# A change to a kernel

A Trainium2 kernel in raw Bass. Each change is traced through the code before it is run; then its result is given, and at the end why.

## The inputs

From the reference program:

~~~python
kernel_name = 'mk_prb_d4_jaxref_r4_5b6fe6'
~~~

The reference program's inputs, by name, type and shape:

~~~text
L0_attn_x: float32 [8, 512, 256]
L0_attn_Wq: float32 [256, 256]
L0_attn_bq: float32 [256]
L0_attn_Wk: float32 [256, 256]
L0_attn_bk: float32 [256]
L0_attn_Wv: float32 [256, 256]
L0_attn_bv: float32 [256]
L0_attn_Wo: float32 [256, 256]
L0_attn_bo: float32 [256]
L0_attn_J_attn: float32 [16, 16, 16]
L0_attn_lambda_attn: float32 []
L0_ffn_W1: float32 [1024, 256]
L0_ffn_b1: float32 [1024]
L0_ffn_W2: float32 [256, 1024]
L0_ffn_b2: float32 [256]
L0_ffn_scale: float32 []
L1_attn_Wq: float32 [256, 256]
L1_attn_Wk: float32 [256, 64]
L1_attn_Wv: float32 [256, 64]
L1_attn_Wo: float32 [256, 256]
L1_ffn_slot_init: float32 [64, 256]
L1_ffn_slot_scale: float32 [64, 1]
L1_ffn_w1: float32 [128, 512]
L1_ffn_b1: float32 [128]
L1_ffn_w2: float32 [64, 128]
L1_ffn_b2: float32 [64]
L1_ffn_gru_wih: float32 [768, 256]
L1_ffn_gru_whh: float32 [768, 256]
L1_ffn_gru_bih: float32 [768]
L1_ffn_gru_bhh: float32 [768]
L1_ffn_wv: float32 [256, 256]
L1_ffn_bv: float32 [256]
L1_ffn_wo: float32 [256, 256]
L1_ffn_bo: float32 [256]
L1_ffn_tau: float32 [1]
L2_attn_W_in: float32 [256, 1024]
L2_attn_conv_w: float32 [512, 1, 4]
L2_attn_W_x: float32 [512, 32]
L2_attn_W_dt: float32 [16, 512]
L2_attn_b_dt: float32 [512]
L2_attn_W_Bp: float32 [16, 512]
L2_attn_D_param: float32 [512]
L2_attn_W_out: float32 [512, 256]
L2_ffn_Wg: float32 [256, 8]
L2_ffn_W1: float32 [8, 256, 352]
L2_ffn_W2: float32 [8, 256, 352]
L2_ffn_W3: float32 [8, 352, 256]
L2_ffn_Ws1: float32 [256, 704]
L2_ffn_Ws2: float32 [256, 704]
L2_ffn_Ws3: float32 [704, 256]
L3_attn_Wq: float32 [256, 256]
L3_attn_Wk: float32 [256, 256]
L3_attn_Wv: float32 [256, 256]
L3_attn_Wo: float32 [256, 256]
L3_ffn_ln_gamma: float32 [256]
L3_ffn_ln_beta: float32 [256]
L3_ffn_fc1_q: int32 [256, 1024]
L3_ffn_fc1_scales: float32 [2, 1024]
L3_ffn_fc1_bias: float32 [1024]
L3_ffn_fc2_q: int32 [1024, 256]
L3_ffn_fc2_scales: float32 [8, 256]
L3_ffn_fc2_bias: float32 [256]
~~~

## The kernel

This version passes the check below. Parts that the changes do not touch are left out, as marked.

~~~python
from contextlib import ExitStack
import concourse.bass as bass
from concourse import mybir
F32 = mybir.dt.float32
BF16 = mybir.dt.bfloat16
F32R = mybir.dt.float32r
I32 = mybir.dt.int32
U32 = mybir.dt.uint32
ACT = mybir.ActivationFunctionType
ALU = mybir.AluOpType
AX = mybir.AxisListType.X
P = 128
BATCH, SEQ, DIM = 8, 512, 256
# ... lines 14 to 16 left out
GROUPS, GH = 4, 4
# ... lines 18 to 39 left out
    def at(self, l, it, k=0):
# ... lines 41 to 63 left out
        self.l, self.it, self.count = l, it, 0
# ... lines 65 to 97 left out
def e_uses(g, first=0, last=TT):
    return [(("E", g, kt, hp), "act") for kt in range(first, last) for hp in range(2)]
# ... lines 100 to 137 left out
def e3_uses(g, first=0, last=GH):
    return [(("E", g, h), "act") for h in range(first, last)]
# ... lines 140 to 144 left out
def build(nc, d, out):
    ctx = ExitStack()
    with ctx:
        def sb(name, shape, dt=F32, stack=ctx):
            return stack.enter_context(nc.sbuf_tensor(name, shape, dt))
        def ps(name, n=512, dt=F32):
            return ctx.enter_context(nc.psum_tensor(name, [P, n], dt))
        def sem(name):
            return ctx.enter_context(nc.semaphore(name))
# ... lines 154 to 299 left out
        def pe_project(pe, l, it, name, weight, m, width=P, rhs=None, offset=0):
# ... lines 301 to 303 left out
            for k in range(KT):
                ins = nc.tensor.matmul(sc.tile(l, name)[0:width, :], weight[:, k, m * P + offset:m * P + offset + width],
# ... lines 306 to 316 left out
        def pe_scores(pe, l, it, g, i, q, k):
            name = ("S", g, i)
            h, qt = i // TT, i % TT
# ... lines 320 to 323 left out
            nc.tensor.matmul(sc.tile(l, name)[:], q(g, h)[:, qt * P:(qt + 1) * P].bitcast(F32R), k(g, h).bitcast(F32R),
                             start=True, stop=True).then_inc(sc.full.sem, 1)
        def pe_max_rows(pe, l, it, g):
# ... lines 327 to 329 left out
            for qt in range(TT):
                ins = nc.tensor.transpose(bank_m[0:8, qt * P:(qt + 1) * P],
                                          msplit[:, g % 2, qt, :, :].rearrange("p a h -> p (a h)"), ident[:])
# ... lines 333 to 347 left out
        def pe_weigh_values(pe, l, it, g, kt, kv=lambda g, h: GH * g + h):
# ... lines 349 to 359 left out
        def pe0(pe, it):
# ... lines 361 to 413 left out
            for g in range(GROUPS):
                for kt in range(TT):
                    at = S3_AT if g == 1 else S_AT
                    half = (at[kt] + at[kt + 1]) // 2
                    def maxima(first, last):
                        if g + 2 < GROUPS:
                            for i in range(first, last):
# ... lines 421 to 446 left out
        def pe_weigh(pe, l, it, n, kv=lambda g, h: GH * g + h):
# ... lines 448 to 487 left out
        def act_exp(act, l, it, g, kt, hp, n=2 * SEQ):
# ... lines 489 to 529 left out
        def dve_split(dve, l, it, step, i, src, scale, ready, n=P):
# ... lines 531 to 537 left out
        def dve_values(dve, l, it, bias, n=NH):
# ... lines 539 to 547 left out
        def dve_max(dve, l, it, step, g, i):
            name = ("S", g, i)
            h, qt = i // TT, i % TT
            dve.wait_ge(*sc.filled(l, it, name))
            nc.vector.tensor_reduce(nmax[:, g % 2, qt, h:h + 1], sc.tile(l, name)[:], AX, ALU.max,
# ... lines 553 to 575 left out
        def dve0(dve, it, step):
# ... lines 577 to 602 left out
            for g in range(GROUPS):
                at = S3_AT if g == 1 else S_AT
                for n, (first, last) in enumerate(((0, at[2]), (at[2], at[3]), (at[3], 16))):
                    if g + 2 < GROUPS:
                        for i in range(first, last):
# ... lines 608 to 654 left out
        def sp_stack(sp, l, it, g, side, tile, size, width, heads):
            src = parts_dram[side, 0:2 * size, :].rearrange("(a e h) n -> (a e) h n", a=2, e=width)
            for first, n, at in ((0, 2, 0), (0, 1, 2)) if side == 0 else ((0, 1, 0), (0, 2, 1)):
                sp.dma_start(tile[at * width:(at + n) * width], src[first * width:(first + n) * width, heads])\
# ... lines 659 to 676 left out
        def sp_rounds(sp, l, it, stores, stack, q_rows):
            front, back = FRONT[l], BACK[l]
            if back:
                sp_load_next(sp, l, it)
                sp_max_rows(sp, l, it, 1, q_rows)
                sp_max_rows(sp, l, it, 2, q_rows)
            if front:
                for g in range(GROUPS):
                    sp.wait_ge(*stack_loaded[g].at(l, it))
                    fence(sp)
                for i, where in enumerate(stores):
                    sp_store_parts(sp, l, it, i, where)
                for i in range(2):
                    sp.wait_ge(*parts_stored[i].at(l, it, 16 * 2))
                    fence(sp)
                stack(0)
            if back:
                sp_max_rows(sp, l, it, 3, q_rows)
            if front:
                stack(1)
            if back:
                sp_gather_heads(sp, l, it, 0)
                sp_gather_heads(sp, l, it, 1)
            if front:
                stack(2)
                sp_max_rows(sp, l, it, 0, q_rows)
            if back:
                sp_gather_heads(sp, l, it, 2)
            if front:
                stack(3)
            if back:
                sp_gather_heads(sp, l, it, 3)
                sp_store_out(sp, l, it)
        def sp0(sp, it):
            l = ALL0
            for j, first in enumerate((1, 2, 9, 10)):
# ... lines 713 to 718 left out
                sp.dma_start(rows[:, j, :], xn[first:first + 7:2, 0, 0:DIM]).then_inc(rows_loaded.sem, 16)
# ... lines 720 to 723 left out
            def stack(g):
# ... lines 725 to 734 left out
            for g in range(3):
                stack(g)
# ... lines 737 to 740 left out
            stack(3)
# ... lines 742 to 875 left out
        def pe1(pe, l, it):
# ... lines 877 to 901 left out
            for g in range(GROUPS):
                for kt in range(TT):
                    def maxima(first, last):
                        if back if g < 2 else front:
                            for i in range(first, last):
# ... lines 907 to 1027 left out
        def dve1(dve, l, it, step):
# ... lines 1029 to 1105 left out
            def maxima(g, first, last):
                for i in range(first, last):
# ... lines 1108 to 1125 left out
                maxima(3, 8, 12)
                dve_normalise_heads(dve, l, it, 0)
                maxima(3, 12, 16)
            if front:
                weigh_slots()
            if back:
                update_slots()
            for g in range(2):
                for first, last in ((0, 8), (8, 12), (12, 16)):
                    if front:
                        maxima(g, first, last)
                    if back and first == 0:
                        dve_invert_sums(dve, l, it, g + 1)
                    if back and first == 8:
                        dve_normalise_heads(dve, l, it, g + 1)
            if back:
                dve_invert_sums(dve, l, it, GROUPS - 1)
                dve_normalise_heads(dve, l, it, GROUPS - 1)
                dve_add_out(dve, l, it)
            step.end()
        def pool1(pool, l, it, step):
            step.begin(l, it)
            if BACK[l]:
                ln_rsqrt(pool, l, it, step, 1)
                pool_residual(pool, l, it, step)
            step.end()
        def sp1(sp, l, it):
            def stack(g):
                if BACK[l]:
                    sp.wait_ge(*st.filled(l, it, ("E", g, TT - 1, 1)))
                heads = slice(GH * g, GH * g + GH)
                sp_stack(sp, l, it, g, 0, q_1[:, g, :, :], DIM, HD, heads)
                sp_stack(sp, l, it, g, 1, k_1[:, g:g + 1, :], 64, HD, slice(g, g + 1))
            sp_rounds(sp, l, it, [(i // 2, (i % 2) * (P if i < 2 else 32), DIM if i < 2 else 64, P if i < 2 else 32)
                                  for i in range(4)], stack, lambda g: q_1[96:98, g, :, :])
        full.close()
        l3 = ExitStack()
        raw = ExitStack()
        fc1_q = sb("fc1_q", [P, KT * 1024], I32, raw)
        fc1_s = sb("fc1_s", [P, KT * 1024], F32, raw)
        fc2_q = sb("fc2_q", [P, 8 * DIM], I32, raw)
        fc2_s = sb("fc2_s", [P, 8 * DIM], F32, raw)
        raw.close()
        q_3 = sb("q_3", [P, GROUPS, GH, SEQ], F32, l3)
        k_3 = sb("k_3", [P, GROUPS, GH, SEQ], F32, l3)
        src3 = sb("src3", [P, 4, SEQ], F32, l3)
        wq3 = sb("wq3", [P, KT, DIM], F32, l3)
        wk3 = sb("wk3", [P, KT, DIM], F32, l3)
        wv3 = sb("wv3", [P, KT, DIM], F32, l3)
        wo3 = sb("wo3", [P, KT, DIM], F32, l3)
        mask_q = sb("mask_q", [P, 3, DIM], BF16, l3)
        mask_k = sb("mask_k", [P, 2, DIM], BF16, l3)
        gamma = sb("gamma", [P, KT], F32, l3)
        beta = sb("beta", [P, KT], F32, l3)
        hn = sb("hn", [P, TT, DIM], F32, l3)
        hT = sb("hT", [P, KT, SEQ], F32, l3)
        stats3 = sb("stats3", [P, TT, 6], F32, l3)
        mv3 = sb("mv3", [P, TT, 2], F32, l3)
        veps3 = sb("veps3", [P, TT], F32, l3)
        rstd3 = sb("rstd3", [P, TT], F32, l3)
        fc1 = sb("fc1", [P, KT, 1024], F32, l3)
        fc2 = sb("fc2", [P, 8, DIM], F32, l3)
        fc1_b = sb("fc1_b", [P, 8], F32, l3)
        probs3 = sb("probs3", [P, 2, GH * BAND], F32, l3)
        hid3 = sb("hid3", [P, 8, SEQ], F32, l3)
        l3.close()
        attn.close()
        loads3 = [(wq3, d["wq3"]), (wk3, d["wk3"]), (wv3, d["wv3"]), (mask_q, d["mask_q"]), (mask_k, d["mask_k"]),
                  (gamma, d["gamma"]), (beta, d["beta"]), (fc1_q, d["fc1_q"]), (fc1_s, bc("fc1_s", KT * 1024)),
                  (fc1_b, d["fc1_b"]), (fc2_q, d["fc2_q"]), (fc2_s, bc("fc2_s", 8 * DIM)), (wo3, d["wo3"])]
        loaded3 = sem("loaded3")
        N3 = 16 * (len(loads3) + 1)
        dve_set3, pool_set3 = sem("dve_set3"), sem("pool_set3")
        moments3 = sig("moments3", [0, 0, 0, TT], "vector")
        rstd3_ready = sig("rstd3_ready", [0, 0, 0, 1], "gpsimd")
        hn_ready = sig("hn_ready", [0, 0, 0, TT], "vector")
        def sp_setup3(sp):
            sp.wait_ge(*y_stored.at(PRE3, 0))
            for dst, src in loads3:
                sp.dma_start(dst[:], src).then_inc(loaded3, 16)
# ... lines 1206 to 1218 stand in the diff
            nc.gpsimd.tensor_scalar(bias_bc[:, 0, :], bias_bc[:, 0, :], 0.5, None, ALU.mult).then_inc(pool_set3, 1)
        def pe3(pe, l, it):
            front, back = FRONT[l], BACK[l]
            def hidden(i):
                if i == 0:
                    pe.wait_ge(*done(st, l, it, "T2"))
                pe_project(pe, l, it, ("H", i), fc1, i, P, hT)
            def scores(g, i):
                h, j = i // 2, i % 2
                name = ("S", g, i)
                if i == 0:
                    pe.wait_ge(*stack_ready(l, it, g))
                for s in sc.vacated(l, it, name):
                    pe.wait_ge(*s)
                tile = sc.tile(l, name)
                nc.tensor.matmul(tile[:], ident_bf[:], mask_q[:, j:j + 2, :].rearrange("p a n -> p (a n)"),
                                 start=True, stop=False)
                for n in range(2):
# ... lines 1237 to 1244 stand in the diff
                if h == 0:
                    pe.wait_ge(*max_rows_loaded(l, it, g))
                for s in st.vacated(l, it, name):
                    pe.wait_ge(*s)
                tile = st.tile(l, name)
                mask = mask_k[:, :, :].rearrange("p a n -> p (a n)")
                for j in range(2):
                    n = SEQ - P * j
# ... lines 1253 to 1260 stand in the diff
                for s in pu.vacated(l, it, ("U", g)):
                    pe.wait_ge(*s)
                for qt in range(TT):
                    for kt in range(max(0, qt - 1), qt + 1):
                        for h in range(GH):
                            at = kt * DIM + (qt - kt) * P
                            ins = nc.tensor.matmul(bank_u[32 * h:32 * h + 32, qt * P:(qt + 1) * P],
                                                   vext[:, kt, GH * g + h, :], probs3[:, g % 2, h * BAND + at:h * BAND + at + P],
                                                   start=(kt == max(0, qt - 1)), stop=(kt == qt))
                ins.then_inc(pv_done.sem, 1)
            if back:
                pe_values(pe, l, it, wv3)
                for s in st.vacated(l, it, "T2"):
                    pe.wait_ge(*s)
                pe.wait_ge(*hn_ready.at(l, it, TT))
                for f in range(KT):
                    for t in range(TT):
                        ins = nc.tensor.transpose(st.tile(l, "T2")[:, f * SEQ + t * P:f * SEQ + (t + 1) * P],
                                                  hn[:, t, f * P:(f + 1) * P], ident[:])
                ins.then_inc(st.full.sem, 1)
                for i in range(4):
                    hidden(i)
            for g in range(GROUPS):
                for h in range(GH):
                    if back:
                        scores_t(g, h)
                        if h == 0 and g < GROUPS - 1:
                            pe_max_rows(pe, l, it, g + 1)
                    if back if g < 2 else front:
                        for i in range(2):
                            scores((g + 2) % GROUPS, 2 * h + i)
                    if back and h == 0 and g:
                        weigh(g - 1)
                    if back and g and h == 1:
                        pe_turn_sums(pe, l, it, g - 1)
                    if back and g and h == 2:
                        pe_spread_sums(pe, l, it, g - 1)
                    if front and h == 1 and g == 3:
                        pe_max_rows(pe, l, it, 0)
                if front and g == 0:
                    pe_transpose_xn(pe, l, it)
                    pe.wait_ge(*done(st, l, it, "T"))
                    pe_project(pe, l, it, "Q0", wq3, 0)
                    pe_project(pe, l, it, "K0", wk3, 0)
                    pe_project(pe, l, it, "Q1", wq3, 1)
                    pe_project(pe, l, it, "K1", wk3, 1)
                if back and g == 1:
                    for i in range(4, 8):
                        hidden(i)
            if back:
                for s in st.vacated(l, it, "OUT"):
                    pe.wait_ge(*s)
                pe.wait_ge(*done(sc, l, it, ("H", 7)))
                for t in range(TT):
                    for i in range(8):
                        nc.tensor.matmul(st.tile(l, "OUT")[:, t * DIM:(t + 1) * DIM], hid3[:, i, t * P:(t + 1) * P],
                                         fc2[:, i, :], start=(i == 0 and t % 2 == 0), stop=False)
                    if t == 0:
                        weigh(GROUPS - 1)
                    if t == 1:
                        pe_turn_sums(pe, l, it, GROUPS - 1)
                    if t == 2:
                        pe_spread_sums(pe, l, it, GROUPS - 1)
                pe_out_heads(pe, l, it, wo3)
        def act3(act, l, it, step):
            front, back = FRONT[l], BACK[l]
            step.begin(l, it)
            def hidden(i):
                act.wait_ge(*sc.filled(l, it, ("H", i)))
                nc.scalar.activation(hid3[:, i, :], sc.tile(l, ("H", i))[:], ACT.Silu,
                                     bias=fc1_b[:, i:i + 1]).then_inc(sc.free["act"].sem, 1)
            if back:
                act.wait_ge(*st.filled(l, it, "T2"))
                for f in range(KT):
                    ins = nc.scalar.activation(hT[:, f, :], st.tile(l, "T2")[:, f * SEQ:(f + 1) * SEQ], ACT.Identity,
                                               bias=beta[:, f:f + 1], scale=gamma[:, f:f + 1])
                ins.then_inc(st.free["act"].sem, 1)
                for i in range(4):
                    hidden(i)
            for g in range(GROUPS):
# ... lines 1341 to 1350 left out
                        if h == 0 and g:
                            act_copy_sums(act, l, it, g - 1)
                    if front and h == 1 and g == 3:
                        act_max_rows(act, l, it, 0)
                if front and g == 0:
                    act_copy_xnT(act, l, it)
                    for i, name in enumerate(("Q0", "K0", "Q1", "K1")):
                        act.wait_ge(*sc.filled(l, it, name))
                        if i == 0:
                            act.wait_ge(*split.at(l, it))
                        nc.scalar.activation(src3[:, i, :], sc.tile(l, name)[:], ACT.Copy).then_inc(sc.free["act"].sem, 1)
                if back and g == 1:
                    for i in range(4, 8):
                        hidden(i)
            if back:
                act_copy_sums(act, l, it, GROUPS - 1)
            step.end()
        def dve3(dve, l, it, step):
            front, back = FRONT[l], BACK[l]
            step.begin(l, it)
            def maxima(g, first, last):
                for i in range(first, last):
                    h, j = i // 2, i % 2
                    dve.wait_ge(*sc.filled(l, it, ("S", g, i)))
                    nc.vector.tensor_reduce(nmax[:, g % 2, 2 * j:2 * j + 2, h],
                                            sc.tile(l, ("S", g, i))[:, :].rearrange("p (a n) -> p a n", a=2), AX, ALU.max,
                                            negate=True).then_inc(sc.free["dve"].sem, 1)
                if last == 8:
                    dve_split_max(dve, l, it, step, g, ("S", g, 7))
            if back:
                dve.wait_ge(*xn_ready.at(l, it))
                for t in range(TT):
                    step.mark(nc.vector.bn_stats(stats3[:, t, :], xn[:, t, 0:DIM]))
                step.wait()
                fence(dve)
                for t in range(TT):
                    nc.vector.bn_aggr(mv3[:, t, :], stats3[:, t, :]).then_inc(moments3.sem, 1)
                dve_values(dve, l, it, None)
                dve.wait_ge(*rstd3_ready.at(l, it, 1))
                for t in range(TT):
                    nc.vector.tensor_scalar(hn[:, t, :], xn[:, t, 0:DIM], mv3[:, t, 0:1], rstd3[:, t:t + 1],
                                            ALU.subtract, ALU.mult).then_inc(hn_ready.sem, 1)
                ln_stats(dve, l, it, step, 1)
                maxima(2, 0, 4)
                dve.wait_ge(*xres_ready.at(l, it, 1))
                ln_normalise(dve, l, it, 1)
                maxima(2, 4, 8)
            if front:
                for i, name in enumerate(("Q0", "K0", "Q1", "K1")):
                    dve_split(dve, l, it, step, i, src3[:, i, :], 1.0 if i % 2 else 0.25, done(sc, l, it, name))
            for g, part in ((3, back), (0, front), (1, front)):
                for first, last in ((0, 4), (4, 6), (6, 8)):
                    if part:
                        maxima(g, first, last)
                    if back and first == 0:
                        dve_invert_sums(dve, l, it, (g + 1) % GROUPS)
                    if back and first == 4:
                        dve_normalise_heads(dve, l, it, (g + 1) % GROUPS)
            if back:
                dve_invert_sums(dve, l, it, GROUPS - 1)
                dve_normalise_heads(dve, l, it, GROUPS - 1)
                dve_add_out(dve, l, it)
            step.end()
        def pool3(pool, l, it, step):
            step.begin(l, it)
            if BACK[l]:
                pool.wait_ge(*moments3.at(l, it, TT))
                fence(pool)
                step.mark(nc.gpsimd.tensor_scalar(veps3[:], mv3[:, :, 1], EPS, None, ALU.add))
                step.wait()
                nc.gpsimd.tensor_tensor(rstd3[:], veps3[:], mhalf[:], ALU.pow).then_inc(rstd3_ready.sem, 1)
                ln_rsqrt(pool, l, it, step, 1)
                pool.wait_ge(*xres_loaded.at(l, it, 16))
                step.mark(nc.gpsimd.tensor_tensor(xres[:], xres[:], bias_bc[:, 0:1, :].to_broadcast([P, TT, DIM]), ALU.add))
                step.wait()
                nc.gpsimd.tensor_tensor(xres[:], xres[:], xn[:, :, 0:DIM], ALU.add).then_inc(xres_ready.sem, 1)
            step.end()
        def sp3(sp, l, it):
            def stack(g):
                if BACK[l]:
# ... lines 1431 to 1437 stand in the diff
        wx = sb("wx", [P, CT, 48], F32, l2)
        wx_raw = sb("wx_raw", [P, CT, 32], F32, l2)
        wdb = sb("wdb", [48, SEQ], F32, l2)
        bdt = sb("bdt", [P, CT], F32, l2)
        dpar = sb("dpar", [P, CT], F32, l2)
        wout = sb("wout", [P, CT, DIM], F32, l2)
        wg = sb("wg", [P, KT, 8], F32, l2)
        prio = sb("prio", [P, 8], F32, l2)
        moe_a = sb("moe_a", [P, NE, KT, 352], F32, l2)
        moe_b = sb("moe_b", [P, NE, KT, 352], F32, l2)
        moe_c = sb("moe_c", [P, NE, 3, DIM], F32, l2)
        xc = sb("xc", [P, CT, SEQ + 3], F32, l2)
        cv = sb("cv", [P, CT, SEQ], F32, l2)
        u = sb("u", [P, CT, SEQ], F32, l2)
        sz = sb("sz", [P, CT, SEQ], F32, l2)
        xp = sb("xp", [48, SEQ], F32, l2)
        dtb = sb("dtb", [P, CT, SEQ], F32, l2)
        ub = sb("ub", [P, CT, SEQ], F32, l2)
        sil = sb("sil", [P, 2, SEQ], F32, l2)
        hm = sb("hm", [P, 2, 3, SEQ], F32, l2)
        rl = sb("rl", [P, TT, 8], F32, l2)
        hot = sb("hot", [P, 2, TT, 8], F32, l2)
        tmp8 = sb("tmp8", [P, 2, TT, 8], F32, l2)
        vtop = sb("vtop", [P, 8, TT], F32, l2)
        wtok = sb("wtok", [P, TT, 8], F32, l2)
        l2.close()
        loads2 = [(win, d["win"]), (wg, d["wg"]), (prio, bc("prio", 8)), (conv, d["conv"]), (wx_raw, d["wx"]),
                  (bdt, d["bdt"]), (dpar, d["dpar"])]
        loaded2, loaded2b, dve_set2 = sem("loaded2"), sem("loaded2b"), sem("dve_set2")
        N2 = 16 * len(loads2)
        moe_loaded = [sem(f"moe_loaded{e}") for e in range(NE)]
        cv_ready = sig("cv_ready", [0, 0, CT, 0], "vector")
        u_ready = sig("u_ready", [0, 0, CT, 0], "scalar")
        dt_raw = sig("dt_raw", [0, 0, CT, 0], "vector")
        dt_ready = sig("dt_ready", [0, 0, CT, 0], "scalar")
        gap_ready = sig("gap_ready", [0, 0, 1, 0], "vector")
        gap_exp = sig("gap_exp", [0, 0, 1, 0], "scalar")
        hm_ready = sig("hm_ready", [0, 0, 3 * NE, 0], "vector")
        y_ready = sig("y_ready", [0, 0, 1, 0], "vector")
        def sp_setup2(sp):
            sp.wait_ge(*y_stored.at(ALL2, 0))
            for dst, src in loads2:
                sp.dma_start(dst[:], src).then_inc(loaded2, 16)
            for e in (8, 9, 0):
                for dst, name in ((moe_a, "moe_a"), (moe_b, "moe_b"), (moe_c, "moe_c")):
                    sp.dma_start(dst[:, e], d[name][:, e]).then_inc(moe_loaded[e], 16)
            sp.dma_start(wdb[0:16, :], d["wdt"]).then_inc(loaded2b, 16)
            sp.dma_start(wdb[32:48, :], d["wbp"]).then_inc(loaded2b, 16)
            sp.dma_start(wout[:], d["wout"]).then_inc(loaded2b, 16)
            for e in range(1, 8):
                for dst, name in ((moe_a, "moe_a"), (moe_b, "moe_b"), (moe_c, "moe_c")):
                    sp.dma_start(dst[:, e], d[name][:, e]).then_inc(moe_loaded[e], 16)
        def dve_setup2(dve):
            dve.wait_ge(loaded2, N2)
            nc.vector.memset(xc[:, :, 0:3], 0.0).then_inc(dve_set2, 1)
            nc.vector.memset(wx[:, :, 16:32], 0.0).then_inc(dve_set2, 1)
            nc.vector.tensor_copy(wx[:, :, 0:16], wx_raw[:, :, 0:16]).then_inc(dve_set2, 1)
            nc.vector.tensor_copy(wx[:, :, 32:48], wx_raw[:, :, 16:32]).then_inc(dve_set2, 1)
        def pe2(pe, it):
            l = ALL2
            pe_transpose_xn(pe, l, it)
            pe.wait_ge(*done(st, l, it, "T"))
            for s in sc.vacated(l, it, "R"):
                pe.wait_ge(*s)
            for t in range(TT):
                for k in range(KT):
                    ins = nc.tensor.matmul(sc.tile(l, "R")[:, t * 8:t * 8 + 8], xnT[:, k, t * P:(t + 1) * P], wg[:, k, :],
                                           start=(k == 0), stop=(k == 1))
            ins.then_inc(sc.full.sem, 1)
            for c in range(CT):
                pe_project(pe, l, it, ("XC", c), win, c)
            for c in range(CT):
                pe_project(pe, l, it, ("Z", c), win, CT + c)
            def expert_in(e):
                pe.wait_ge(moe_loaded[e], 48)
                for i, (at, n) in enumerate(HT):
                    pe_project(pe, l, it, ("A", e, i), moe_a[:, e], 0, n, None, at)
                    pe_project(pe, l, it, ("B", e, i), moe_b[:, e], 0, n, None, at)
            def expert_out(e, order):
                for s in st.vacated(l, it, ("Y", e)):
# ... lines 1518 to 1729 left out
            sp.dma_start(dst, xres[:]).then_inc(y_stored.sem, 16)
        loads0 = [(ident, d["ident"]), (wq0, d["wq0"]), (wk0, d["wk0"]), (wv0, d["wv0"]), (bq0, d["bq0"]), (bk0, d["bk0"]),
                  (vbias, bc("bv0", DIM)), (w1, d["w1"]), (j_rows, d["j0"]), (same_head, d["same_head"]),
                  (lam, bc("lam0", 1)), (lscale, bc("scale0", 1, 4)), (b10, d["b10"]), (w2, d["w2"]), (wo0, d["wo0"])]
        N0 = 16 * (len(loads0) + 2)
        @block.sync
        def _(sp):
            open_signals(sp, "sync")
            sp.dma_start(xl[:], x_tok[0]).then_inc(x_loaded.sem, 16)
            for dst, src in loads0:
                sp.dma_start(dst[:], src).then_inc(consts, 16)
            sp.dma_start(bias_bc[:, 0, :], bc("bo0", DIM)).then_inc(consts, 16)
            sp.dma_start(bias_bc[:, 1, :], bc("b20", DIM)).then_inc(consts, 16)
            with sp.Fori(0, BATCH) as it:
                sp0(sp, it)
            sp_setup1(sp)
            sp1(sp, PRE1, 0)
            with sp.Fori(0, BATCH - 1) as it:
                sp1(sp, MAIN1, it)
            sp1(sp, POST1, 0)
            sp_setup2(sp)
            with sp.Fori(0, BATCH) as it:
                sp2(sp, it)
            sp_setup3(sp)
            sp3(sp, PRE3, 0)
            with sp.Fori(0, BATCH - 1) as it:
                sp3(sp, MAIN3, it)
            sp3(sp, POST3, 0)
            sp.wait_ge(y_stored.sem, y_stored.start + 16 * BATCH * LAYERS)
        @block.gpsimd
        def _(pool):
            open_signals(pool, "gpsimd")
            step = Chain(pool, sem("pool_step"), spread([1, 1, 1, 3]), 2)
            nc.gpsimd.memset(mhalf[:], -0.5).then_inc(step.sig.sem, 1)
            pool.wait_ge(step.sig.sem, 1)
            pool.wait_ge(ln_moments.sem, TT)
            fence(pool)
            nc.gpsimd.tensor_scalar(veps[:], mv[:, :, 1], EPS, None, ALU.add).then_inc(step.sig.sem, 1)
            pool.wait_ge(step.sig.sem, 2)
            nc.gpsimd.tensor_tensor(rstd[:], veps[:], mhalf[:], ALU.pow).then_inc(ln_rstd.sem, 1)
            pool.wait_ge(consts, N0)
            nc.gpsimd.memset(xn[:, :, DIM:DIM + 1], 1.0).then_inc(pool_setup, 1)
            nc.gpsimd.memset(vext[:, :, :, HD:32], 1.0).then_inc(pool_setup, 1)
            nc.gpsimd.tensor_tensor(bias_bc[:, 0, :], bias_bc[:, 0, :], bias_bc[:, 1, :], ALU.add).then_inc(pool_setup, 1)
            pool.wait_ge(dve_setup, 6)
            pool.wait_ge(pool_setup, 3)
            with pool.Fori(0, BATCH) as it:
                pool0(pool, it, step)
            pool.wait_ge(loaded1, N1)
            pool.wait_ge(dve_pre1, 11)
            pool1(pool, PRE1, 0, step)
            with pool.Fori(0, BATCH - 1) as it:
                pool1(pool, MAIN1, it, step)
            pool1(pool, POST1, 0, step)
            pool.wait_ge(loaded2, N2)
            with pool.Fori(0, BATCH) as it:
                pool2(pool, it, step)
            pool_setup3(pool)
            pool.wait_ge(pool_set3, 2)
            pool3(pool, PRE3, 0, step)
            with pool.Fori(0, BATCH - 1) as it:
                pool3(pool, MAIN3, it, step)
            pool3(pool, POST3, 0, step)
        @block.scalar
        def _(act):
            open_signals(act, "scalar")
            step = Chain(act, sem("act_step"), spread([0, 0, 4, 0]))
            act.sem_inc(step.sig.sem, 1)
            act.dma_start(xs[0:BATCH, :, :], d["x"]).then_inc(xs_copied, 16)
            act.dma_start(xs[BATCH * LAYERS, :, :], d["x"][0]).then_inc(xs_copied, 16)
            act.wait_ge(dve_setup, 6)
            act.wait_ge(pool_setup, 3)
            with act.Fori(0, BATCH) as it:
                act0(act, it, step)
            act.wait_ge(dve_set1, 5)
            act.wait_ge(dve_pre1, 11)
            act1(act, PRE1, 0, step)
            with act.Fori(0, BATCH - 1) as it:
                act1(act, MAIN1, it, step)
            act1(act, POST1, 0, step)
# ... lines 1810 to 1816 stand in the diff
            act3(act, POST3, 0, step)
        @block.vector
        def _(dve):
            open_signals(dve, "vector")
            step = Chain(dve, sem("dve_step"), spread(STEPS_DVE), TT)
            dve.wait_ge(x_loaded.sem, 16)
            for t in range(TT):
                nc.vector.bn_stats(stats[:, t, :], xl[:, t, :]).then_inc(step.sig.sem, 1)
            dve.wait_ge(step.sig.sem, TT)
            fence(dve)
            for t in range(TT):
                nc.vector.bn_aggr(mv[:, t, :], stats[:, t, :]).then_inc(ln_moments.sem, 1)
            ln_normalise(dve, 0, 0, 0)
            dve.wait_ge(consts, N0)
            nc.vector.tensor_copy(ident_bf[:], ident[:]).then_inc(dve_setup, 1)
            nc.vector.memset(k_a[96:98, :, :, :], 1.0).then_inc(dve_setup, 1)
            nc.vector.tensor_scalar(lmask[:], ident[0:4, 0:4], lscale[:, 0:1], None, ALU.mult).then_inc(dve_setup, 1)
            nc.vector.tensor_scalar(same_head[:], same_head[:], lam[:, 0:1], None, ALU.mult).then_inc(dve_setup, 1)
            dve.wait_ge(dve_setup, 4)
            for k in range(KT):
                nc.vector.tensor_tensor(jbd[:, k, :, :], j_rows[:, k, :, None].to_broadcast([P, HD, NH]),
                                        same_head[:, None, :].to_broadcast([P, HD, NH]), ALU.mult).then_inc(dve_setup, 1)
            dve.wait_ge(pool_setup, 3)
            with dve.Fori(0, BATCH) as it:
                dve0(dve, it, step)
            dve_setup1(dve)
            dve1(dve, PRE1, 0, step)
            with dve.Fori(0, BATCH - 1) as it:
                dve1(dve, MAIN1, it, step)
            dve1(dve, POST1, 0, step)
            dve_setup2(dve)
            dve.wait_ge(dve_set2, 4)
            with dve.Fori(0, BATCH) as it:
                dve2(dve, it, step)
            dve_setup3(dve)
            dve.wait_ge(pool_set3, 2)
            dve3(dve, PRE3, 0, step)
            with dve.Fori(0, BATCH - 1) as it:
                dve3(dve, MAIN3, it, step)
            dve3(dve, POST3, 0, step)
        @block.tensor
        def _(pe):
            open_signals(pe, "tensor")
            pe.wait_ge(dve_setup, 6)
            pe.wait_ge(pool_setup, 3)
            with pe.Fori(0, BATCH) as it:
                pe0(pe, it)
            pe_setup1(pe)
            pe.wait_ge(dve_set1, 5)
            pe.wait_ge(dve_pre1, 11)
            pe1(pe, PRE1, 0)
            with pe.Fori(0, BATCH - 1) as it:
                pe1(pe, MAIN1, it)
            pe1(pe, POST1, 0)
# ... lines 1871 to 1877 stand in the diff
                pe3(pe, MAIN3, it)
            pe3(pe, POST3, 0)
def kernel(**inputs):
    import numpy as np
    from concourse import bacc
    from concourse.bass_utils import run_bass_kernel_spmd
    def arr(name):
        return np.ascontiguousarray(inputs[name])
    def by_rows(w):
        return np.ascontiguousarray(w.reshape(-1, P, w.shape[-1]).transpose(1, 0, 2))
    def columns(b):
        return np.ascontiguousarray(b.reshape(-1, P).T)
    def dim_major(w):
        return w.reshape(NH, HD, *w.shape[1:]).swapaxes(0, 1).reshape(w.shape)
    a = {
        "x": arr("L0_attn_x"),
        "ident": np.eye(P, dtype=np.float32),
        "wq0": by_rows(dim_major(arr("L0_attn_Wq")).T),
        "wk0": by_rows(dim_major(arr("L0_attn_Wk")).T),
        "wv0": by_rows(arr("L0_attn_Wv").T),
        "wo0": by_rows(arr("L0_attn_Wo").T),
        "bq0": columns(dim_major(arr("L0_attn_bq"))),
        "bk0": columns(dim_major(arr("L0_attn_bk"))),
        "bv0": arr("L0_attn_bv"),
        "bo0": arr("L0_attn_bo"),
        "j0": by_rows(arr("L0_attn_J_attn").swapaxes(0, 1).reshape(DIM, HD)),
        "same_head": np.tile(np.eye(NH, dtype=np.float32), (P // NH, 1)),
        "lam0": arr("L0_attn_lambda_attn").reshape(1),
        "w1": by_rows(arr("L0_ffn_W1").T),
        "b10": columns(arr("L0_ffn_b1")),
        "w2": by_rows(arr("L0_ffn_W2").T),
        "b20": arr("L0_ffn_b2"),
        "scale0": arr("L0_ffn_scale").reshape(1),
    }
    def even_odd(w, heads):
        return w.reshape(DIM, heads, HD // 2, 2).transpose(0, 3, 2, 1).reshape(DIM, heads * HD)
    inverse = (1.0 / 10000.0 ** (np.arange(0, DIM, 2, dtype=np.float32) / np.float32(DIM))).astype(np.float32)
    angle = np.arange(SEQ, dtype=np.float32)[:, None] * inverse[None, :]
    angle_q = angle.reshape(SEQ, NH, HD // 2).transpose(2, 1, 0).reshape(P, SEQ)
    angle_k = np.repeat(angle[:, :HD // 2].T, 4, axis=0)
    w1_1 = arr("L1_ffn_w1")
    a |= {
        "wq1": by_rows(even_odd(arr("L1_attn_Wq"), NH)),
        "wk1": by_rows(even_odd(arr("L1_attn_Wk"), 4)),
        "wv1": by_rows(arr("L1_attn_Wv")),
        "wo1": by_rows(arr("L1_attn_Wo")),
        "cos1": np.cos(angle_q), "sin1": np.sin(angle_q),
        "cosk": np.cos(angle_k), "sink": np.sin(angle_k),
        "w1x": by_rows(w1_1[:, :DIM].T), "w1s": by_rows(w1_1[:, DIM:].T),
        "b11": columns(arr("L1_ffn_b1")),
        "w21": np.ascontiguousarray(arr("L1_ffn_w2").T),
        "b21": arr("L1_ffn_b2"),
        "tau": arr("L1_ffn_tau"),
        "slots": arr("L1_ffn_slot_init"), "slot_scale": arr("L1_ffn_slot_scale"),
        "wih": by_rows(arr("L1_ffn_gru_wih").T), "whh": by_rows(arr("L1_ffn_gru_whh").T),
        "bih": columns(arr("L1_ffn_gru_bih")), "bhh": columns(arr("L1_ffn_gru_bhh")),
        "wvs": by_rows(arr("L1_ffn_wv").T), "bvs": columns(arr("L1_ffn_bv")),
        "wos": by_rows(arr("L1_ffn_wo").T), "bo1": arr("L1_ffn_bo"),
    }
    def experts(name, shared):
        w = np.concatenate([arr(name), shared], axis=0)
        return np.ascontiguousarray(w.reshape(NE, -1, P, w.shape[-1]).transpose(2, 0, 1, 3))
    def halves(name):
        return arr(name).reshape(DIM, 2, 352).transpose(1, 0, 2)
    w3 = np.concatenate([arr("L2_ffn_W3"), arr("L2_ffn_Ws3").reshape(2, 352, DIM)], axis=0)
    w3 = np.concatenate([w3, np.zeros((NE, 32, DIM), np.float32)], axis=1)
    conv_w = arr("L2_attn_conv_w").reshape(CT, P, 4).transpose(1, 0, 2)
    a |= {
        "win": by_rows(arr("L2_attn_W_in")),
        "conv": np.ascontiguousarray(conv_w),
        "wx": by_rows(arr("L2_attn_W_x")),
        "wdt": arr("L2_attn_W_dt"), "wbp": arr("L2_attn_W_Bp"),
        "bdt": columns(arr("L2_attn_b_dt")), "dpar": columns(arr("L2_attn_D_param")),
        "wout": by_rows(arr("L2_attn_W_out")),
        "wg": by_rows(arr("L2_ffn_Wg")),
        "prio": np.arange(8, 0, -1, dtype=np.float32),
        "moe_a": experts("L2_ffn_W1", halves("L2_ffn_Ws1")),
        "moe_b": experts("L2_ffn_W2", halves("L2_ffn_Ws2")),
        "moe_c": np.ascontiguousarray(w3.reshape(NE, 3, P, DIM).transpose(2, 0, 1, 3)),
    }
# ... lines 1958 to 1961 left out
    after = np.where(key > query, 0, low)
# ... lines 1963 to 1980 left out
~~~

## The check

Each version is built for the chip and then run in the instruction-level simulator with its race detector on. The run must end, and the outputs must be finite and agree with the reference within bounds. A version can fail by a data race, a semaphore race, a deadlock, NaN or inf, wrong values, a read of memory that it has not written, or a refusal by the build. The simulator fills memory that was never written with NaN and refuses most reads of bytes that still belong to an earlier tile.

## Change 1, to the kernel above

~~~diff
--- before.py
+++ after.py
@@ -1206,13 +1206,16 @@
             sp.dma_start(bias_bc[:, 0, :], bc("fc2_b", DIM)).then_inc(loaded3, 16)
         def dve_setup3(dve):
             dve.wait_ge(loaded3, N3)
-            nc.vector.memset(k_3[32:50, :, :, :], 1.0).then_inc(dve_set3, 1)
+            nc.vector.memset(k_3[0:96, :, :, :], 0.0).then_inc(dve_set3, 1)
+            nc.vector.memset(k_3[96:98, :, :, :], 1.0).then_inc(dve_set3, 1)
             nc.vector.scalar_tensor_tensor(fc1[:, :, :].rearrange("p k n -> p (k n)"), fc1_q[:], -128.0, fc1_s[:],
                                            ALU.add, ALU.mult).then_inc(dve_set3, 1)
             nc.vector.tensor_scalar(fc2_s[:], fc2_s[:], 0.5, None, ALU.mult).then_inc(dve_set3, 1)
-            dve.wait_ge(dve_set3, 3)
+            dve.wait_ge(dve_set3, 4)
             nc.vector.scalar_tensor_tensor(fc2[:, :, :].rearrange("p k n -> p (k n)"), fc2_q[:], -128.0, fc2_s[:],
                                            ALU.add, ALU.mult).then_inc(dve_set3, 1)
+            dve.wait_ge(dve_set3, 5)
+            nc.vector.memset(q_3[0:96, :, :, :], 0.0).then_inc(dve_set3, 1)
         def pool_setup3(pool):
             pool.wait_ge(loaded3, N3)
             nc.gpsimd.memset(vext[:, :, :, HD:32], 1.0).then_inc(pool_set3, 1)
@@ -1237,8 +1240,8 @@
                     qt = 2 * j + n
                     first = max(0, qt - 1) * P
                     width = (qt + 1) * P - first
-                    ins = nc.tensor.matmul(tile[:, (n + 1) * DIM - width:(n + 1) * DIM], q_3[0:48, g, h, qt * P:(qt + 1) * P].bitcast(F32R),
-                                           k_3[0:48, g, h, first:first + width].bitcast(F32R), start=False, stop=(n == 1))
+                    ins = nc.tensor.matmul(tile[:, (n + 1) * DIM - width:(n + 1) * DIM], q_3[0:96, g, h, qt * P:(qt + 1) * P].bitcast(F32R),
+                                           k_3[0:96, g, h, first:first + width].bitcast(F32R), start=False, stop=(n == 1))
                 ins.then_inc(sc.full.sem, 1)
             def scores_t(g, h):
                 name = ("E", g, h)
@@ -1253,8 +1256,8 @@
                     nc.tensor.matmul(tile[:, j * SEQ:j * SEQ + n], ident_bf[:], mask[:, 0:n], start=True, stop=False)
                     for kt in (2 * j, 2 * j + 1):
                         w = min(2 * P, SEQ - kt * P)
-                        ins = nc.tensor.matmul(tile[:, kt * DIM:kt * DIM + w], k_3[0:50, g, h, kt * P:(kt + 1) * P].bitcast(F32R),
-                                               q_3[0:50, g, h, kt * P:kt * P + w].bitcast(F32R), start=False, stop=(kt % 2 == 1))
+                        ins = nc.tensor.matmul(tile[:, kt * DIM:kt * DIM + w], k_3[0:98, g, h, kt * P:(kt + 1) * P].bitcast(F32R),
+                                               q_3[0:98, g, h, kt * P:kt * P + w].bitcast(F32R), start=False, stop=(kt % 2 == 1))
                 ins.then_inc(st.full.sem, 1)
             def weigh(g):
                 pe.wait_ge(*done(st, l, it, ("E", g, GH - 1)))
@@ -1431,7 +1434,7 @@
                     sp.wait_ge(*st.filled(l, it, ("E", g, GH - 1)))
                 for side, tile in enumerate((q_3, k_3)):
                     sp_stack(sp, l, it, g, side, tile[:, g, :, :], DIM, HD, slice(GH * g, GH * g + GH))
-            sp_rounds(sp, l, it, [(i % 2, i // 2 * P, DIM, P) for i in range(4)], stack, lambda g: q_3[48:50, g, :, :])
+            sp_rounds(sp, l, it, [(i % 2, i // 2 * P, DIM, P) for i in range(4)], stack, lambda g: q_3[96:98, g, :, :])
         l2 = ExitStack()
         win = sb("win", [P, KT, 1024], F32, l2)
         conv = sb("conv", [P, CT, 4], F32, l2)
@@ -1810,7 +1813,7 @@
             act.wait_ge(dve_set2, 4)
             with act.Fori(0, BATCH) as it:
                 act2(act, it, step)
-            act.wait_ge(dve_set3, 4)
+            act.wait_ge(dve_set3, 6)
             act3(act, PRE3, 0, step)
             with act.Fori(0, BATCH - 1) as it:
                 act3(act, MAIN3, it, step)
@@ -1871,7 +1874,7 @@
             pe.wait_ge(dve_set2, 4)
             with pe.Fori(0, BATCH) as it:
                 pe2(pe, it)
-            pe.wait_ge(dve_set3, 4)
+            pe.wait_ge(dve_set3, 6)
             pe.wait_ge(pool_set3, 2)
             pe3(pe, PRE3, 0)
             with pe.Fori(0, BATCH - 1) as it:
~~~

### Trace

1. The diff, in order.
 - `dve_setup3`: the memset of `k_3[32:50]` to 1.0 becomes `k_3[0:96]` = 0.0 and `k_3[96:98]` = 1.0. The inner wait on `dve_set3` goes from 3 to 4, and a wait for 5 and a memset `q_3[0:96]` = 0.0 are added.
 - `scores`: both operands go from `[0:48]` to `[0:96]`.
 - `scores_t`: both operands go from `[0:50]` to `[0:98]`.
 - `sp3`: the maxima rows go from `q_3[48:50]` to `q_3[96:98]`.
 - ACT and PE entry waits on `dve_set3`: 4 becomes 6.

2. Count of `dve_set3`. Increments in DVE order: memset k zeros (1), memset k ones (2), fc1 `scalar_tensor_tensor` (3), `fc2_s` scale (4), fc2 `scalar_tensor_tensor` (5), memset q (6). `dve.wait_ge(dve_set3, 4)` has exactly four increments issued before it, so it can only be met by all four. `wait_ge(dve_set3, 5)` likewise has exactly five. The outside waits are 6, the total. No increment is ambiguous, and the semaphore is never cleared in the printed lines. No hang follows: no printed line shows DVE waiting on PE or ACT inside `dve_setup3`.

3. Does the new memset of `q_3` destroy weights? The `raw` stack holds `fc1_q` (2*1024*4 = 8192 bytes a partition), `fc1_s` (8192), `fc2_q` (8*256*4 = 8192) and `fc2_s` (8192), 32768 bytes in all. After `raw.close()`, `q_3` is allocated first, with 4*4*512*4 = 32768 bytes. It covers exactly the four raw tensors. A memset of `q_3` before the dequantisation would wipe them. The readers are the fc1 instruction (count 3), `fc2_s` scaling (4) and the fc2 instruction (5). The memset stands after `dve.wait_ge(dve_set3, 5)`, so all three have completed. The raw DMAs have landed by `dve.wait_ge(loaded3, N3)`. The order holds.

4. Does the early memset of `k_3[0:96]` hit raw data? `k_3` starts at 32768 bytes past the raw base and ends at 65536, outside the 32 KiB of raw tensors. `fc1` and `fc2`, the dequantised outputs, are allocated later in `l3`, past `src3` and the weights. No overlap. The layer-2 tensors share this range across partitions. The memset waits for `loaded3` at N3. Those loads are issued only after `sp.wait_ge(*y_stored.at(PRE3, 0))`, that is after the last layer-2 output is stored. The output depends on the experts, the scan and the router, and the old memset at partitions 32 to 49 touched the same free bytes under the same wait. The lines of layer 2 that would show each last reader are left out; the printed wait covers anything the output depends on.

5. Which rows does the stack fill? `HD`: 16 heads in 256 columns (`GROUPS, GH = 4, 4`), so 16. `sp_stack` writes `tile[at * width:(at + n) * width]` with width 16. Side 0 has (n=2, at=0), rows 0 to 31, and (n=1, at=2), rows 32 to 47. Side 1 has rows 0 to 15 and rows 16 to 47. Rows 0 to 47 are data; rows 48 to 95 stay at the memset's zeros on both sides, as no printed writer touches them.

6. `scores`: the contraction over 0:96 is the old sum over 48 rows plus 48 rows of 0*0. The value is unchanged. `q_3` rows 48 to 95 were written by the q memset; had it been missing, they would hold quantised int32 bits from `fc1_q` or `fc2_s`. Reading starts after `pe.wait_ge(dve_set3, 6)`, so the zeros are in place.

7. `scores_t`: `k_3[0:98]` times `q_3[0:98]`. Rows 96 and 97 of k are 1.0; the same rows of q hold the two parts of the negated maxima, written through `lambda g: q_3[96:98, g, :, :]`. The sum is data + 0 + maxima parts, as with rows 48 and 49 before. First trip, g=0, h=0: `pe.wait_ge(*max_rows_loaded(l, it, g))` stands before the matmul. For g=0 the load is made in the front half of the previous step by `sp_max_rows(sp, l, it, 0, q_rows)`; for g=1 to 3 it comes in the back half. A middle trip (g=2, h=1) relies on the g=2 wait made at h=0. The last trip, g=3, waits likewise. All rows in 0:98 are written. No printed line of layer 3 still uses 48:50 as maxima rows.

8. Are the first stack DMAs ordered after the zero memsets? SP itself has no wait on `dve_set3`. In PRE3, `stack(0)` follows the waits `parts_stored[i].at(l, it, 16 * 2)`. Those stores carry the output of `dve_split`, which is given `done(sc, l, it, name)` for Q0, K0, Q1, K1. These need ACT's `activation(src3[...])`, which waits for PE's projections. PE begins `pe3` only after `dve_set3` reaches 6. So the chain is memset complete, then PE, ACT, DVE split, SP store, SP stack. Each link is a semaphore on the producing instruction, and the DMA waits are for the full count. The race closes, for k and q alike. The inside of `sp_store_parts` is left out; the stored parts can exist only after the split.

9. Is the first write of `q_3[96:98]` ordered against the raw tensors' readers in those partitions? The raw tensors occupy all 128 partitions, and the q memset covers only 0 to 95. The maxima DMA for g=0 in PRE3 stands after `stack(3)` in SP's program, and it derives from maxima of scores that PE computed after count 6. The raw readers ended at 5. Ordered.

10. Later iterations. Stack reloads write rows 0 to 47 after `sp.wait_ge(*st.filled(l, it, ("E", g, GH - 1)))`, the full signal of the last `scores_t` of the group. `scores` for groups 2 and 3 reads 0:96 in the back half. The SP maxima load writes 96:98, disjoint from 0:96. Before the change the pair was 0:48 against 48:50, also disjoint. `scores_t` reads 0:98 and meets the maxima writes under the same two signals as before. The widened reads add only rows that nothing rewrites, so no new conflicting pair arises.

11. Legality. The memsets start at partitions 0 and 96; `k_a[96:98]` has the same shape in the printed code, and 0:96 is a start at zero. Both are fp32 in SBUF on DVE. Operands in `scores` and `scores_t` both start at partition 0 and have equal row counts, 96 with 96 and 98 with 98, at most 128. Output shapes and PSUM banks are unchanged. The start flags stay with the mask matmul, which clears the written bits over its bank, and the following matmuls keep `start=False`. The Trainium skill's PSUM page ties that clearing to the output's bank and quadrants, so the contraction size does not enter. SBUF size does not change.

12. Neighbours on DVE. The two k memsets write disjoint partitions and need no order. The q memset is followed by `dve.wait_ge(pool_set3, 2)` and `dve3`, whose first vector work in PRE3 is the splits, which write neither `q_3` nor raw bytes. The VectorE page warns that same-engine read-after-write needs a semaphore; no DVE instruction reads `q_3` or `k_3` in the printed lines. ACT's raised wait is harmless since all six increments come without ACT's help.

13. Weighing. No fault was found. The riskiest new access is the memset of `q_3[0:96]` over the dequantisation inputs, closed before it by `dve.wait_ge(dve_set3, 5)` and after it by `pe.wait_ge(dve_set3, 6)`, through which every stack DMA is reached. What remains uncertain is the left-out text of layer 2's last readers and `sp_max_rows`. The forecast is that the version passes with unchanged values.

Verdict before the run: it passes the check (chance of passing: 93 in 100).

### Result

The version passed the check. It also gave the right result on a Trainium2 chip.

## Why change 1 passed

A near version failed with a data race:

~~~text
RaceCondition: Single-core race (core 0)
READ(fc1_q) without proper synchronization with prior op WRITE(q_3) which is DVE instruction #3257, but this READ is only synchronized with DVE instructions through #3254.
Prior Instruction I-4652 : DVE Memset out=[dt.float32@q_3_set:[[8192, 96], [1, 8192]]] mode=Const constant=0  update:S[dve_set3]++1
[cut]
~~~

From that version to this one:

~~~diff
--- before.py
+++ after.py
@@ -1209,11 +1209,12 @@
             nc.vector.memset(k_3[0:96, :, :, :], 0.0).then_inc(dve_set3, 1)
             nc.vector.memset(k_3[96:98, :, :, :], 1.0).then_inc(dve_set3, 1)
-            nc.vector.memset(q_3[0:96, :, :, :], 0.0).then_inc(dve_set3, 1)
             nc.vector.scalar_tensor_tensor(fc1[:, :, :].rearrange("p k n -> p (k n)"), fc1_q[:], -128.0, fc1_s[:],
                                            ALU.add, ALU.mult).then_inc(dve_set3, 1)
             nc.vector.tensor_scalar(fc2_s[:], fc2_s[:], 0.5, None, ALU.mult).then_inc(dve_set3, 1)
-            dve.wait_ge(dve_set3, 5)
+            dve.wait_ge(dve_set3, 4)
             nc.vector.scalar_tensor_tensor(fc2[:, :, :].rearrange("p k n -> p (k n)"), fc2_q[:], -128.0, fc2_s[:],
                                            ALU.add, ALU.mult).then_inc(dve_set3, 1)
+            dve.wait_ge(dve_set3, 5)
+            nc.vector.memset(q_3[0:96, :, :, :], 0.0).then_inc(dve_set3, 1)
         def pool_setup3(pool):
             pool.wait_ge(loaded3, N3)
~~~

`q_3` reuses the memory of the closed `raw` stack. It takes 4 * 4 * 512 * 4 = 32768 bytes a partition, and with KT = 2 the four raw tensors take 4 * 8192 = 32768, so zeroing `q_3[0:96]` overwrites `fc1_q`, `fc1_s`, `fc2_q` and `fc2_s` in those partitions. `dve.wait_ge(dve_set3, 5)` holds the memset until the fc1 instruction (count 3), the `fc2_s` scaling (4) and the fc2 instruction (5) have completed. `pe.wait_ge(dve_set3, 6)` then keeps the widened matmul reads behind the zeros.

The near version puts the `q_3` memset before the first dequantisation. Its message names that pair: WRITE(q_3) is DVE instruction #3257, and READ(fc1_q) is synchronized only through #3254. No wait stands between them. A wait alone would remove the race there but leave `fc1_q` and `fc1_s` overwritten with zeros in 96 partitions before the fc1 instruction reads them (not run), so the place of the memset matters as well as the count. The overlap and the orders come from the code; that an unsynchronised write and read count as a race on one engine comes from the message, and the VectorE page likewise says program order does not make such a pair safe.

The trace in hindsight. The forecast was right. Step 3 decided it: it found the overlap of `q_3` with the raw tensors and closed it with `dve.wait_ge(dve_set3, 5)`. Step 9 is false in "stands after `stack(3)`": `sp_rounds` issues `sp_max_rows(sp, l, it, 0, q_rows)` after `stack(2)` and before `stack(3)`; its other ground, the dependence on scores computed after count 6, still orders it. Step 6 is false in "quantised int32 bits from `fc1_q` or `fc2_s`": `fc2_s` is declared F32. Step 10 is too broad in "add only rows that nothing rewrites": `scores_t` now also reads rows 96 and 97, which SP rewrites with the maxima; they take the place of rows 48 and 49 under the same signals, so its conclusion stands. Step 4 rested on left-out layer 2 lines, step 8 in part on `sp_store_parts`, and step 10 on `sp_max_rows`; the passing run reported no race at any of them.

To carry over. When a memset is added on a tensor allocated after another stack was closed, add up the bytes to find which old tensors it covers, and place it behind a wait (or, for accesses on its own engine, a wait or an explicit drain) that covers the last reads and writes of each, directly or through other waits, even when those are on the same VectorE queue.
